# A change to a kernel

A Trainium2 kernel in raw Bass. Each change is traced through the code before it is run; then its result is given, and at the end why.

## The inputs

From the reference program:

~~~python
kernel_name = 'mk_macaron_d1_jaxref_r4_c7fbf4'
~~~

The reference program's inputs, by name, type and shape:

~~~text
L0_attn_hidden_states: float32 [8, 512, 256]
L0_attn_Wq: float32 [256, 256]
L0_attn_bq: float32 [256]
L0_attn_Wk: float32 [256, 256]
L0_attn_bk: float32 [256]
L0_attn_Wv: float32 [256, 256]
L0_attn_bv: float32 [256]
L0_ffn_gamma1: float32 [256]
L0_ffn_Wq: float32 [256, 256]
L0_ffn_bq: float32 [256]
L0_ffn_Wdown: float32 [256, 64]
L0_ffn_bdown: float32 [64]
L0_ffn_Wup: float32 [64, 512]
L0_ffn_bup: float32 [512]
L0_ffn_Wo: float32 [256, 256]
L0_ffn_bo: float32 [256]
L0_ffn_gamma2: float32 [256]
L0_ffn_Wg: float32 [256, 8]
L0_ffn_bg: float32 [8]
L0_ffn_We: float32 [8, 256, 256]
~~~

## The kernel

This version passes the check below. Parts that the changes do not touch are left out, as marked.

~~~python
from contextlib import ExitStack
import concourse.bass as bass
from concourse import mybir
F32 = mybir.dt.float32
F32R = mybir.dt.float32r
ALU = mybir.AluOpType
ACT = mybir.ActivationFunctionType
AX = mybir.AxisListType
P = 128
# ... lines 10 to 17 stand in the diff
    while live:
        live.sort(key=lambda x: x[2] / x[1])
# ... lines 20 to 25 left out
def ffn_plan(B, NT, KC, with_weights):
    plan = []
    put = lambda *piece: plan.append(piece)
# ... lines 29 to 36 left out
    def front(s):
# ... lines 38 to 42 left out
        for p in range(NT // 2):
            put("q", s, p)
            yield
            put("kv", s, p)
            yield
# ... lines 48 to 59 stand in the diff
                put("turn_probs", c - 1)
# ... lines 61 to 71 stand in the diff
            yield
        for k in range(KC):
            put("oT", s, k)
# ... lines 75 to 82 left out
        yield
        for k in range(KC):
# ... lines 85 to 92 stand in the diff
    def experts(s):
        for i in range(NT):
# ... lines 95 to 102 left out
    for step in range(B + 3):
# ... lines 104 to 113 left out
    plan = []
    put = lambda *piece: plan.append(piece)
# ... lines 116 to 156 left out
class Chain:
    def __init__(self, sem):
        self.sem, self.n = sem, 0
    def step(self, ins):
        self.n += 1
        ins.then_inc(self.sem, 1)
def macaron(nc, a, out):
    x_dram = a["L0_attn_hidden_states"]
    B, S, D = x_dram.shape
    NT = S // P
    KC = D // P
    L = a["L0_ffn_Wdown"].shape[1]
    E = a["L0_ffn_We"].shape[0]
# ... lines 170 to 181 stand in the diff
            return ctx.enter_context(nc.semaphore(name))
        def sbt(scope, name, shape, dt=F32):
            return scope.enter_context(nc.sbuf_tensor(name, shape, dt))
# ... lines 185 to 191 stand in the diff
        ones2 = sbt(ctx, "ones2", [P, P], F32R)
        wq = sbt(ctx, "wq", [P, 2, KC, D], F32R)
        wo = sbt(ctx, "wo", [P, 2, KC, D], F32R)
# ... lines 195 to 210 stand in the diff
        dve_own, act_own, pool_own = (Chain(sem(n)) for n in ("dve_own", "act_own", "pool_own"))
        s_const, s_pad, s_consts_dve, s_hi, s_lo = (sem(n) for n in ("s_const", "s_pad", "s_consts_dve", "s_hi", "s_lo"))
# ... lines 213 to 215 left out
        s_q, s_q_turned, s_kv, s_kv_turned = (sem(n) for n in ("s_q", "s_q_turned", "s_kv", "s_kv_turned"))
        s_kvx = {w: sem("s_kvx" + w) for w in "VPA"}
        (s_score, s_sub, s_exp, s_rc, s_pT, s_at, s_attend, s_on) = (
            sem(n) for n in ("s_score", "s_sub", "s_exp", "s_rc", "s_pT", "s_at", "s_attend", "s_on"))
# ... lines 220 to 227 stand in the diff
                             "a_vm", "a_v"))
        (a_score, a_max, a_shift, a_exp, a_total, a_inv, a_norm, a_values, a_ct, a_ctT, a_add) = (
            sem(n) for n in ("a_score", "a_max", "a_shift", "a_exp", "a_total", "a_inv", "a_norm",
                             "a_values", "a_ct", "a_ctT", "a_add"))
        def product(e, out_ap, terms, opened=False):
# ... lines 233 to 240 stand in the diff
        def ffn(tag):
            phase = 0 if tag == "a" else 1
            k0 = phase * B
            plan = ffn_plan(B, NT, KC, phase == 0)
            with ExitStack() as scope:
                def sb(name, shape, dt=F32):
                    return sbt(scope, f"{name}{tag}", shape, dt)
                raw = sb("bn_raw", [P, NT, 6])
                mv = [sb(f"mv{n}", [P, NT, 2]) for n in range(4)]
                rs = [sb(f"rs{n}", [P, 4, NT]) for n in range(4)]
# ... lines 251 to 265 stand in the diff
                xs2 = sb("xs2", [P, NT, D])
# ... lines 267 to 280 stand in the diff
                for n in (KC * 2 * L, KC * D, KC * D, 2 * D, NB):
                    ends.append(ends[-1] + n)
                raw_d = stage[:, ends[0]:ends[1]].rearrange("p (k r l) -> p k r l", k=KC, r=2)
# ... lines 284 to 286 left out
                raw_g = sb("raw_g", [P, KC, E])[:, :, :]
                raw_b = stage[0:2, ends[4]:ends[5]]
                bhi = h2[1][0:2, :, :, :].rearrange("p x k t -> p (x k t)").bitcast(F32)[:, 0:NB]
# ... lines 290 to 296 stand in the diff
                        return s_la_lo, job
                    if name == "q":
                        return s_q_turned, k + piece[2] + 1
                    if name == "kv":
                        return s_kv_turned, k + piece[2] + 1
                    if name == "scores":
                        return s_sub, c
                    if name == "turn_probs":
                        return s_at, c
# ... lines 306 to 327 stand in the diff
                        k = k0 + s
# ... lines 329 to 331 left out
                        if name == "hT":
                            kk = piece[2]
# ... lines 334 to 339 left out
                        elif name == "down":
# ... lines 341 to 343 left out
                            terms = [(wd[:, y_, kk, :], hT[:, x_, kk, :]) for kk in range(KC) for x_, y_ in THREE]
                            product(e, psum[:, b, :], terms).then_inc(s_down, 1)
                        elif name == "q":
                            p = piece[2]
# ... lines 348 to 354 stand in the diff
                        elif name == "kv":
                            p = piece[2]
                            if k == 0 and p == 0:
                                e.wait_ge(s_lo, 4)
# ... lines 359 to 402 stand in the diff
                                pr = 2 * s + i // 2
                                e.wait_ge(s_ot, 2 * k0 + pr + 1)
                                ins = e.transpose(psum[:, b, i * P:(i + 1) * P], ot[pr % 2][:, i % 2, kk * P:(kk + 1) * P],
                                                  ident[:, :])
                            ins.then_inc(s_oT, 1)
                        elif name == "wo":
                            p = piece[2]
# ... lines 410 to 416 stand in the diff
                        elif name == "h2T":
                            kk = piece[2]
                            e.wait_ge(s_xs2, k + 1)
                            for i in range(NT):
                                ins = e.transpose(psum[:, b, i * P:(i + 1) * P], xs2[:, i, kk * P:(kk + 1) * P], ident[:, :])
                            ins.then_inc(s_h2T, 1)
                        elif name == "gate":
# ... lines 424 to 441 stand in the diff
                                if (n - 3) % 2 == 0:
                                    e.wait_ge(s_ev, 4 * (ug // 4) + (ug % 4) // 2 * 2 + 2)
                                else:
                                    e.wait_ge(s_y, 4 * (ug // 4) + (ug % 4) // 2 * 2 + 2)
                            product(e, psum[:, u % 3, :], three(h2[s % 2], i, we[:, :, :, 2 * n:2 * n + 2, :])).then_inc(s_em, 1)
                def dve_program(e):
                    own = dve_own
                    def split_lo(dst_lo, src, dst_hi, load, count, hi):
                        e.wait_ge(load, count)
                        e.wait_ge(s_hi, hi)
# ... lines 452 to 459 stand in the diff
                    for piece in plan:
                        name, s = piece[0], piece[1] if len(piece) > 1 else 0
                        k = k0 + s
# ... lines 463 to 496 left out
                        elif name == "weights_early":
# ... lines 498 to 504 left out
                            e.tensor_tensor(bias[0:2, :], raw_b, bhi, ALU.subtract).then_inc(s_lo, 1)
                            split_lo(wu[:, 1], raw_u, wu[:, 0], l_wu, 32, 4)
                        elif name == "weights_late":
                            split_lo(wo[:, 1], raw_o, wo[:, 0], l_wo, 16, 5)
# ... lines 509 to 516 stand in the diff
                            e.scalar_tensor_tensor(out=hT[:, 1, kk, :], in0=psum[:, b, :], scalar=gam[:, 0, kk:kk + 1],
                                                   in1=hT[:, 0, kk, :].bitcast(F32), op0=ALU.mult,
                                                   op1=ALU.subtract).then_inc(s_hT_lo, 1)
                        elif name == "down":
                            up = slice(L, 2 * L)
                            e.wait_ge(s_la_hi, k + 1)
                            e.scalar_tensor_tensor(out=la[up, :], in0=psum[up, b, :], scalar=bdn[up, 0:1],
                                                   in1=la[up, :].bitcast(F32), op0=ALU.add, op1=ALU.subtract).then_inc(s_la_lo, 1)
                        elif name == "q":
# ... lines 526 to 542 stand in the diff
                                        kv[:, 0].rearrange("p b g d -> p g b d"))
                            e.transpose(kvc[n][:, :, 1, :].rearrange("p r h -> p h r"),
                                        kv[:, 1].rearrange("p b g d -> p d b g")).then_inc(s_kv_turned, 1)
# ... lines 546 to 582 stand in the diff
                            e.wait_ge(s_oT_hi, 2 * k + kk + 1)
                            e.tensor_tensor(oT[:, 1, kk, :], psum[:, b, :], oT[:, 0, kk, :].bitcast(F32),
                                            ALU.subtract).then_inc(s_oT_lo, 1)
# ... lines 586 to 591 left out
                        elif name == "half":
# ... lines 593 to 597 left out
                            e.scalar_tensor_tensor(out=xv, in0=x1[:, :, :].rearrange("p i d -> p (i d)"), scalar=0.5,
                                                   in1=xv, op0=ALU.mult, op1=ALU.add).then_inc(s_xh, 1)
                        elif name == "h2T":
                            kk = piece[2]
                            h = h2[s % 2]
                            e.wait_ge(s_h2_hi, 2 * k + kk + 1)
# ... lines 604 to 612 stand in the diff
                                            ALU.subtract).then_inc(s_gsub, 1)
                        elif name == "gate_softmax":
                            g = gate[s % 2]
                            e.wait_ge(s_gexp, k + 1)
# ... lines 617 to 626 left out
                        elif name == "expert" and piece[3] % 2 == 0:
# ... lines 628 to 631 left out
                            for w in range(2):
# ... lines 633 to 636 left out
                                e.scalar_tensor_tensor(out=xi, in0=psum[:, u % 3, w * D:(w + 1) * D],
# ... lines 638 to 658 stand in the diff
                    def split_hi(dst, src, load, count):
                        e.wait_ge(load, count)
                        e.activation(dst, src, ACT.Copy).then_inc(s_hi, 1)
                    if phase == 0:
                        e.preload_act_table_set("natural_log_exp_and_others")
                    for piece in plan:
                        name, s = piece[0], piece[1] if len(piece) > 1 else 0
                        k = k0 + s
                        b = bank_of.get(piece)
# ... lines 668 to 681 stand in the diff
                                e.wait_ge(l_gam1, 16)
                            if s:
                                e.wait_ge(s_kv, 2 * k)
                            e.wait_ge(s_hT, 2 * k + kk + 1)
                            e.activation(hT[:, 0, kk, :], psum[:, b, :], ACT.Copy, scale=gam[:, 0, kk:kk + 1]).then_inc(s_hT_hi, 1)
                        elif name == "down":
# ... lines 688 to 692 left out
                            e.activation(la[:, :], psum[:, b, :], ACT.Identity, bias=bdn[:, 0:1]).then_inc(s_la_hi, 1)
# ... lines 694 to 709 stand in the diff
                            if s:
                                e.wait_ge(s_wo, 2 * k)
                            e.wait_ge(s_oT, 2 * k + kk + 1)
                            e.activation(oT[:, 0, kk, :], psum[:, b, :], ACT.Copy).then_inc(s_oT_hi, 1)
# ... lines 714 to 726 left out
                        elif name == "h2T":
                            kk = piece[2]
                            if k == 0 and kk == 0:
                                e.wait_ge(l_gam2, 16)
                            if s >= 2:
                                e.wait_ge(s_em, 16 * (k - 1))
                            elif phase == 0:
                                e.wait_ge(s_lo, 3)
# ... lines 735 to 747 stand in the diff
                        elif name == "expert" and piece[3] % 2 == 1:
# ... lines 749 to 757 left out
                def pool_program(e):
                    own = pool_own
                    if phase == 0:
# ... lines 761 to 764 left out
                        own.step(e.memset(half_neg[:, :], -0.5))
                        e.memset(ones2f[:, :], 1.0).then_inc(s_const, 1)
# ... lines 767 to 775 stand in the diff
                        r, nm = rs[s % 4], negm[s % 4]
# ... lines 777 to 793 left out
                            expand(e, s, "P", lambda o, src, m_: e.tensor_scalar(o, src, m_, 1.0, ALU.mult, ALU.mult))
# ... lines 795 to 818 left out
                def sp_program(e):
                    if phase == 0:
# ... lines 821 to 826 left out
                        for r in range(2):
# ... lines 828 to 838 stand in the diff
                        e.dma_start(raw_o, a["L0_ffn_Wo"].rearrange("(k c) n -> c k n", c=P)).then_inc(l_wo, 16)
# ... lines 840 to 853 stand in the diff
                            e.dma_start(out[b].rearrange("(p i) d -> p i d", i=NT), X[:, b, :, :]).then_inc(s_out, 16)
                        e.wait_ge(s_out, 16 * B)
# ... lines 856 to 871 left out
        def attention():
# ... lines 873 to 876 left out
            with ExitStack() as scope:
                def sb(name, shape, dt=F32):
                    return sbt(scope, f"{name}_s", shape, dt)
# ... lines 880 to 885 left out
                hT = sb("hT", [P, 2, KC, S], F32R)
# ... lines 887 to 922 left out
                def pe_program(e):
                    for piece in plan:
                        name, bk = piece[0], bank_of.get(piece)
# ... lines 926 to 933 left out
                        elif name == "qk":
# ... lines 935 to 939 left out
                            terms = [(aw[w][:, y_, k, hg * P:(hg + 1) * P], hT[:, x_, k, :]) for k in range(KC) for x_, y_ in THREE]
                            product(e, psum[:, bk, :], terms).then_inc(a_qk, 1)
                        elif name == "v":
# ... lines 943 to 949 stand in the diff
                        elif name == "score":
                            u, half = piece[1:]
# ... lines 952 to 959 left out
                            for hg in range(NHG):
                                for j in (2 * half, 2 * half + 1):
                                    rows = slice(j * GD, (j + 1) * GD)
# ... lines 963 to 967 left out
                        elif name == "shift":
                            u, half = piece[1:]
# ... lines 970 to 1168 left out
    shape = arrays["in_L0_attn_hidden_states"].shape
# ... lines 1170 to 1173 left out
~~~

## The check

Each version is built for the chip and then run in the instruction-level simulator with its race detector on. The run must end, and the outputs must be finite and agree with the reference within bounds. A version can fail by a data race, a semaphore race, a deadlock, NaN or inf, wrong values, a read of memory that it has not written, or a refusal by the build. The simulator fills memory that was never written with NaN and refuses most reads of bytes that still belong to an earlier tile.

## Change 1, to the kernel above

~~~diff
--- before.py
+++ after.py
@@ -10,8 +10,8 @@
 BANK = 512
 LN_EPS = 1e-5
 RMS_EPS = 1e-6
-W_BACK, W_TOK, W_FRONT = 10, 22, 11
-EXPAND = "VPVAVPAA"
+W_BACK, W_TOK, W_FRONT = 9, 10, 11
+EXPAND = "VPAAVPAV"
 THREE = ((0, 0), (1, 0), (0, 1))
 def interleave(*lists):
     live = [[g, n, 0] for g, n in lists if g is not None]
@@ -48,12 +48,12 @@
         if s + 1 < B:
             yield from norm(s + 1)
     def tokens(s):
-        for c in range(4 * s, 4 * s + 4 if s < B else 4 * s + 1):
+        for c in range(2 * s, 2 * s + 2 if s < B else 2 * s + 1):
             if c == 0:
                 put("expand", 0)
-            if c < 4 * B:
+            if c < 2 * B:
                 put("scores", c)
-                if c == 0:
+                if c == 0 and with_weights:
                     put("split_experts")
                 yield
             if c:
@@ -61,11 +61,11 @@
                 yield
                 put("attend", c - 1)
             yield
-            if c + 1 < 4 * B:
+            if c + 1 < 2 * B:
                 put("expand", c + 1)
             yield
-            if c and c % 2 == 0:
-                put("turn_out", c // 2 - 1)
+            if c:
+                put("turn_out", c - 1)
             yield
     def back(s):
         while ("turn_out", 2 * s + 1) not in plan:
@@ -85,8 +85,6 @@
             put("h2T", s, k)
             yield
         put("gate", s)
-        yield
-        put("gateT", s)
         yield
         put("gate_softmax", s)
         yield
@@ -170,12 +168,13 @@
     H, HD = 16, D // 16
     G = 8
     GD = D // G
-    T8 = P // HD
+    T4 = P // HD // 2
     NR = 32
-    CR = NR // 2
+    HALF = P // 2
+    WIN = 3 * H
     HQ = P // GD
     NHG = G // HQ
-    assert S == BANK and KC == 2 and 2 * L == P and T8 == 8 and HD == 16 and HQ == 4
+    assert S == BANK and KC == 2 and 2 * L == P and T4 == 4 and HD == 16 and HQ == 4
     ctx = ExitStack()
     with ctx:
         def sem(name):
@@ -185,7 +184,8 @@
         psum = ctx.enter_context(nc.psum_tensor("psum", [P, 8, BANK], F32))
         X = sbt(ctx, "X", [P, B, NT, D])
         ident = sbt(ctx, "ident", [P, P])
-        mask8 = sbt(ctx, "mask8", [P, T8])
+        mask8 = sbt(ctx, "mask8", [P, 2 * T4])
+        mask4 = sbt(ctx, "mask4", [P, T4])
         half_neg = sbt(ctx, "half_neg", [P, 8])
         row1 = sbt(ctx, "row1", [2, 1])
         ones2f = sbt(ctx, "ones2f", [2, P])
@@ -195,16 +195,16 @@
         wd = sbt(ctx, "wd", [P, 2, KC, 2 * L], F32R)
         wu = sbt(ctx, "wu", [P, 2, 2 * D], F32R)
         wg = sbt(ctx, "wg", [P, 2, KC, E], F32R)
-        NB = 4 * BANK
-        BQ, BU, BO, BV = 0, BANK, 2 * BANK, 3 * BANK
+        we = sbt(ctx, "we", [P, 2, KC, E, D], F32R)
+        BQ, BU, BO, BV, BG = (0, D), (D, 2 * D), (3 * D, D), (4 * D, D), (5 * D, E)
+        NB = 5 * D + E
         bias = sbt(ctx, "bias", [P, NB], F32R)
         gam = sbt(ctx, "gam", [P, 2, KC])
         bdn = sbt(ctx, "bdn", [P, 1])
-        bgate = sbt(ctx, "bgate", [E, 1])
         abq = sbt(ctx, "abq", [P, 2, KC])
         l_x = [sem(f"l_x{b}") for b in range(B)]
         l_wd, l_gam1, l_bdn, l_wq, l_bias, l_wu = (sem("l_" + n) for n in ("wd", "gam1", "bdn", "wq", "bias", "wu"))
-        l_wo, l_wg, l_gam2, l_bgate, l_abq = (sem("l_" + n) for n in ("wo", "wg", "gam2", "bgate", "abq"))
+        l_wo, l_wg, l_gam2, l_abq = (sem("l_" + n) for n in ("wo", "wg", "gam2", "abq"))
         l_we = [sem(f"l_we{k}") for k in range(KC)]
         l_aw = [sem(f"l_aw{n}") for n in range(3)]
         s_out = sem("s_out")
@@ -220,8 +220,8 @@
         s_onT, s_ot = sem("s_onT"), sem("s_ot")
         (s_oT, s_oT_hi, s_oT_lo, s_x1p, s_wo, s_x1, s_sq, s_ms, s_rms2, s_xh, s_xs2) = (
             sem(n) for n in ("s_oT", "s_oT_hi", "s_oT_lo", "s_x1p", "s_wo", "s_x1", "s_sq", "s_ms", "s_rms2", "s_xh", "s_xs2"))
-        (s_h2T, s_h2_hi, s_h2_lo, s_gl, s_gT, s_gTT, s_gsub, s_gexp, s_gate) = (
-            sem(n) for n in ("s_h2T", "s_h2_hi", "s_h2_lo", "s_gl", "s_gT", "s_gTT", "s_gsub", "s_gexp", "s_gate"))
+        (s_h2T, s_h2_hi, s_h2_lo, s_gl, s_gsub, s_gexp, s_gate) = (
+            sem(n) for n in ("s_h2T", "s_h2_hi", "s_h2_lo", "s_gl", "s_gsub", "s_gexp", "s_gate"))
         s_em, s_ev, s_y, s_xi = (sem(n) for n in ("s_em", "s_ev", "s_y", "s_xi"))
         (a_stat, a_rstd, a_xs, a_hT, a_hT_hi, a_hT_lo, a_qk, a_part, a_vm, a_v) = (
             sem(n) for n in ("a_stat", "a_rstd", "a_xs", "a_hT", "a_hT_hi", "a_hT_lo", "a_qk", "a_part",
@@ -233,8 +233,10 @@
             for n, (l, r) in enumerate(terms):
                 ins = e.matmul(out_ap, l, r, start=(n == 0 and not opened), stop=(n == len(terms) - 1), skip_group_check=opened)
             return ins
-        def open_with_bias(e, bank, at):
-            e.matmul(psum[:, bank, :], ones2[:, :], bias[:, at:at + BANK], start=True, stop=False, skip_group_check=True)
+        def open_with_bias(e, bank, at, times):
+            lo, n = at
+            e.matmul(psum[:, bank, 0:times * n].rearrange("p (t n) -> p t n", t=times), ones2[:, :],
+                     bias[:, lo:lo + n].unsqueeze(1).to_broadcast([P, times, n]), start=True, stop=False, skip_group_check=True)
         def three(hl, i, w):
             cols = slice(i * P, (i + 1) * P)
             return [(hl[:, x, k, cols], w[:, y, k]) for k in range(KC) for x, y in THREE]
@@ -251,15 +253,15 @@
                 xs = sb("xs", [P, NT, D])
                 hT = sb("hT", [P, 2, KC, S], F32R)
                 la = sb("la", [P, S], F32R)
-                qc = [sb(f"qc{n}", [P, NR * H + H]) for n in range(3)]
+                qc = [sb(f"qc{n}", [P, NR // 2, WIN]) for n in range(3)]
                 kvc = [sb(f"kvc{n}", [P, NR, 2, HD]) for n in range(3)]
-                kvx = [sb(f"kvx{n}", [P, CR, 2, T8, HD]) for n in range(2)]
+                kvx = [sb(f"kvx{n}", [P, NR, 2, T4, HD]) for n in range(2)]
                 ex = [sb(f"ex{n}", [P, BANK]) for n in range(2)]
                 mx = [sb(f"mx{n}", [P, NR]) for n in range(2)]
                 sm = [sb(f"sm{n}", [P, NR]) for n in range(2)]
                 rc = [sb(f"rc{n}", [P, NR]) for n in range(3)]
-                at = [sb(f"at{n}", [P, CR * H + H]) for n in range(2)]
-                on = [sb(f"on{n}", [P, BANK]) for n in range(2)]
+                at = [sb(f"at{n}", [P, NR // 2, WIN]) for n in range(2)]
+                on = sb("on", [P, BANK])
                 ot = [sb(f"ot{n}", [P, 2, D]) for n in range(2)]
                 oT = sb("oT", [P, 2, KC, S], F32R)
                 x1 = sb("x1", [P, NT, D])
@@ -267,14 +269,12 @@
                 ssq = [sb(f"ssq{n}", [P, NT]) for n in range(2)]
                 rms = [sb(f"rms{n}", [P, NT]) for n in range(2)]
                 h2 = [sb(f"h2{n}", [P, 2, KC, S], F32R) for n in range(2)]
-                gT = sb("gT", [E, S])
                 gl = sb("gl", [P, NT, E])
                 gs = sb("gs", [P, 3, NT])
                 gate = [sb(f"gate{n}", [P, NT, E]) for n in range(2)]
                 y = sb("y", [P, 4, D])
-                we = sb("we", [P, 2, KC, E, D], F32R)
                 negm = [sb(f"negm{n}", [P, 2, NT]) for n in range(4)]
-                we_raw = [kvx[1][:, k * CR // KC:(k + 1) * CR // KC].rearrange("p r w t d -> p (r w t d)").rearrange(
+                we_raw = [kvx[1][:, k * NR // KC:(k + 1) * NR // KC].rearrange("p r w t d -> p (r w t d)").rearrange(
                     "p (e n) -> p e n", e=E) for k in range(KC)]
                 stage = kvx[0][:, :, :, :, :].rearrange("p r w t d -> p (r w t d)")
                 ends = [0]
@@ -290,7 +290,7 @@
                 def freed_by(piece):
                     name, n = piece[0], piece[1]
                     k, job = 2 * (k0 + n), k0 + n + 1
-                    c, pr = 4 * k0 + n + 1, 2 * k0 + n + 1
+                    c = 2 * k0 + n + 1
                     if name == "hT":
                         return s_hT_lo, k + piece[2] + 1
                     if name == "down":
@@ -306,22 +306,33 @@
                     if name == "attend":
                         return s_on, c
                     if name == "turn_out":
-                        return s_ot, pr
+                        return s_ot, c
                     if name == "oT":
                         return s_oT_lo, k + piece[2] + 1
                     if name == "wo":
                         return s_x1, k + piece[2] + 1
                     if name == "h2T":
                         return s_h2_lo, k + piece[2] + 1
-                    if name == "gate":
-                        return s_gT, job
                     return s_gsub, job
-                ring = [p for p in plan if p[0] in ("hT", "down", "q", "scores", "turn_probs", "attend", "oT", "wo", "h2T",
-                                                    "gate", "gateT")]
+                ring = [p for p in plan if p[0] in ("hT", "down", "q", "turn_probs", "turn_out", "oT", "wo", "h2T",
+                                                    "gate")]
                 bank_of = {p: 5 + (n + 1) % 3 for n, p in enumerate(ring)}
                 before = {p: freed_by(ring[n - 3]) for n, p in enumerate(ring) if n >= 3}
-                wide = [p for p in plan if p[0] in ("kv", "turn_out")]
+                wide = [p for p in plan if p[0] in ("kv", "scores", "attend")]
                 before |= {p: freed_by(wide[n - 1]) for n, p in enumerate(wide) if n >= 1}
+                def windows(e, left, right, w):
+                    for turn in range(2):
+                        for a in range(2):
+                            for half in range(2):
+                                for j in range(4):
+                                    for u in range(2):
+                                        rows, bank = slice(u * HALF, (u + 1) * HALF), u ^ turn
+                                        pi = 4 * (2 * bank + a) + j
+                                        ins = e.matmul(psum[32 * j:32 * j + 32, 3 + bank, a * P + u * HALF:a * P + (u + 1) * HALF],
+                                                       left[rows, pi, half * H:half * H + 2 * H],
+                                                       right[rows, 2 * pi + half, w, :, :],
+                                                       start=(half == 0), stop=(half == 1), skip_group_check=True)
+                    return ins
                 def pe_program(e):
                     for piece in plan:
                         name, s = piece[0], piece[1] if len(piece) > 1 else 0
@@ -348,7 +359,7 @@
                             if k == 0 and p == 0:
                                 e.wait_ge(s_consts_dve, 3)
                                 e.wait_ge(s_lo, 3)
-                            open_with_bias(e, b, BQ)
+                            open_with_bias(e, b, BQ, 2)
                             for i in (2 * p, 2 * p + 1):
                                 ins = product(e, psum[:, b, (i % 2) * D:(i % 2 + 1) * D], three(hT, i, wq), True)
                             ins.then_inc(s_q, 1)
@@ -359,44 +370,32 @@
                             e.wait_ge(s_la_lo, k + 1)
                             for i in (2 * p, 2 * p + 1):
                                 terms = [(la[:, i * P:(i + 1) * P], wu[:, y_, :]) for y_ in (0, 1)]
-                                open_with_bias(e, 3 + i % 2, BU)
+                                open_with_bias(e, 3 + i % 2, BU, 1)
                                 ins = product(e, psum[:, 3 + i % 2, :], terms, True)
                             ins.then_inc(s_kv, 1)
                         elif name == "scores":
-                            c, cg, pr, half = s, 4 * k0 + s, s // 2, s % 2
+                            c, cg = s, 2 * k0 + s
                             if c == 0:
                                 e.wait_ge(s_pad, 5 * (phase + 1))
                             for w in "VPA":
                                 e.wait_ge(s_kvx[w], cg + 1)
-                            q, kx = qc[pr % 3], kvx[c % 2]
-                            for r in range(CR):
-                                j, a4 = r % 4, r // 4
-                                at0 = (half * CR + r) * H
-                                ins = e.matmul(psum[32 * j:32 * j + 32, b, a4 * P:(a4 + 1) * P], q[:, at0:at0 + 32],
-                                               kx[:, r, 0, :, :], start=True, stop=True)
-                            ins.then_inc(s_score, 1)
+                            windows(e, qc[c % 3], kvx[c % 2], 0).then_inc(s_score, 1)
                         elif name == "turn_probs":
-                            c, cg = s, 4 * k0 + s
+                            c, cg = s, 2 * k0 + s
                             e.wait_ge(s_exp, cg + 1)
                             for a4 in range(4):
                                 ins = e.transpose(psum[:, b, a4 * P:(a4 + 1) * P], ex[c % 2][:, a4 * P:(a4 + 1) * P], ident[:, :])
                             ins.then_inc(s_pT, 1)
                         elif name == "attend":
-                            c, cg = s, 4 * k0 + s
+                            c, cg = s, 2 * k0 + s
                             e.wait_ge(s_at, cg + 1)
-                            for r in range(CR):
-                                j, a4 = r % 4, r // 4
-                                ins = e.matmul(psum[32 * j:32 * j + 32, b, a4 * P:(a4 + 1) * P],
-                                               at[c % 2][:, r * H:r * H + 32], kvx[c % 2][:, r, 1, :, :], start=True, stop=True)
-                            ins.then_inc(s_attend, 1)
+                            windows(e, at[c % 2], kvx[c % 2], 1).then_inc(s_attend, 1)
                         elif name == "turn_out":
-                            pr, prg = s, 2 * k0 + s
-                            for half in range(2):
-                                e.wait_ge(s_on, 2 * prg + half + 1)
-                                for a4 in range(4):
-                                    ins = e.transpose(psum[:, 3 + half, a4 * P:(a4 + 1) * P],
-                                                      on[half][:, a4 * P:(a4 + 1) * P], ident[:, :])
-                                ins.then_inc(s_onT, 1)
+                            c, cg = s, 2 * k0 + s
+                            e.wait_ge(s_on, cg + 1)
+                            for a4 in range(4):
+                                ins = e.transpose(psum[:, b, a4 * P:(a4 + 1) * P], on[:, a4 * P:(a4 + 1) * P], ident[:, :])
+                            ins.then_inc(s_onT, 1)
                         elif name == "oT":
                             kk = piece[2]
                             for i in range(NT):
@@ -410,7 +409,7 @@
                             if k == 0 and p == 0:
                                 e.wait_ge(s_lo, 5)
                             e.wait_ge(s_oT_lo, 2 * k + 2)
-                            open_with_bias(e, b, BO)
+                            open_with_bias(e, b, BO, 2)
                             for i in (2 * p, 2 * p + 1):
                                 ins = product(e, psum[:, b, (i % 2) * D:(i % 2 + 1) * D], three(oT, i, wo), True)
                             ins.then_inc(s_wo, 1)
@@ -424,18 +423,15 @@
                             if k == 0:
                                 e.wait_ge(s_lo, 6)
                             e.wait_ge(s_h2_lo, 2 * k + 2)
-                            terms = [(wg[:, y_, kk, :], h2[s % 2][:, x_, kk, :]) for kk in range(KC) for x_, y_ in THREE]
-                            product(e, psum[0:E, b, :], terms).then_inc(s_gl, 1)
-                        elif name == "gateT":
-                            e.wait_ge(s_gT, k + 1)
+                            open_with_bias(e, b, BG, NT)
                             for i in range(NT):
-                                ins = e.transpose(psum[:, b, i * E:(i + 1) * E], gT[:, i * P:(i + 1) * P], ident[0:E, 0:E])
-                            ins.then_inc(s_gTT, 1)
+                                ins = product(e, psum[:, b, i * E:(i + 1) * E], three(h2[s % 2], i, wg), True)
+                            ins.then_inc(s_gl, 1)
                         elif name == "expert":
                             i, n = piece[2], piece[3]
                             u = 16 * s + 4 * i + n
                             if s == 0 and i == 0 and n == 0:
-                                e.wait_ge(s_lo, 8 if phase == 0 else 13)
+                                e.wait_ge(s_lo, 8)
                             e.wait_ge(s_h2_lo, 2 * k + 2)
                             if u >= 3:
                                 ug = 16 * k0 + u - 3
@@ -452,8 +448,9 @@
                         e.tensor_tensor(dst_lo, src, dst_hi.bitcast(F32), ALU.subtract).then_inc(s_lo, 1)
                     if phase == 0:
                         e.wait_ge(s_const, 1)
-                        e.tensor_reduce(mask8[:, :], ident[:, :].rearrange("p (t c) -> p t c", t=T8), AX.X,
-                                        ALU.add).then_inc(s_consts_dve, 1)
+                        own.step(e.tensor_reduce(mask8[:, :], ident[:, :].rearrange("p (t c) -> p t c", c=HD), AX.X, ALU.add))
+                        e.wait_ge(own.sem, own.n)
+                        e.tensor_tensor(mask4[:, :], mask8[:, 0:T4], mask8[:, T4:], ALU.add).then_inc(s_consts_dve, 1)
                         e.tensor_copy(row1[:, :], ident[0:2, 1:2]).then_inc(s_consts_dve, 1)
                         e.wait_ge(s_const, 3)
                         e.tensor_copy(ones2[0:2, :], ones2f[:, :]).then_inc(s_consts_dve, 1)
@@ -509,8 +506,7 @@
                             split_lo(wg[:, 1], raw_g, wg[:, 0], l_wg, 16, 6)
                         elif name == "split_experts":
                             for kk in range(KC):
-                                split_lo(we[:, 1, kk], we_raw[kk], we[:, 0, kk], l_we[kk], 16 * (phase + 1),
-                                         (7 if phase == 0 else 12) + kk)
+                                split_lo(we[:, 1, kk], we_raw[kk], we[:, 0, kk], l_we[kk], 16, 7 + kk)
                         elif name == "hT":
                             kk = piece[2]
                             e.wait_ge(s_hT_hi, 2 * k + kk + 1)
@@ -526,17 +522,17 @@
                             p = piece[2]
                             n = (2 * s + p) % 3
                             if 2 * s + p >= 3:
-                                e.wait_ge(s_score, 2 * (2 * k + p - 3) + 2)
+                                e.wait_ge(s_score, 2 * k + p - 2)
                             e.wait_ge(s_q, 2 * k + p + 1)
                             src = psum[:, b, :].rearrange("p (b h d) -> p h b d", b=2, h=H)
-                            dst = qc[n][:, 0:NR * H].rearrange("p (r h) -> p h r", h=H)
-                            e.transpose(dst, src).then_inc(s_q_turned, 1)
+                            wide_q = qc[n][:, :, :].rearrange("p r (e h) -> p h r e", h=H)
+                            e.transpose(wide_q[:, :, :, 0:3:2], src).then_inc(s_q_turned, 1)
                         elif name == "kv":
                             p = piece[2]
                             n = (2 * s + p) % 3
                             if 2 * s + p >= 3:
                                 for w in "VPA":
-                                    e.wait_ge(s_kvx[w], 2 * (2 * k + p - 3) + 2)
+                                    e.wait_ge(s_kvx[w], 2 * k + p - 2)
                             e.wait_ge(s_kv, 2 * k + p + 1)
                             kv = psum[:, 3:5, :].rearrange("p b (g w d) -> p w b g d", w=2, d=HD)
                             e.transpose(kvc[n][:, :, 0, :].rearrange("p r h -> p h r"),
@@ -546,37 +542,38 @@
                         elif name == "expand":
                             expand(e, s, "V", lambda o, src, m_: e.tensor_scalar(o, src, m_, None, ALU.mult))
                         elif name == "scores":
-                            c, cg = s, 4 * k0 + s
+                            c, cg = s, 2 * k0 + s
                             e_, m_, s_, r_ = ex[c % 2], mx[c % 2], sm[c % 2], rc[c % 3]
-                            ps = psum[:, b, :].rearrange("p (t g) -> p t g", g=H)
-                            ev = e_[:, :].rearrange("p (t g) -> p t g", g=H)
+                            ps = psum[:, 3:5, 0:BANK // 2].rearrange("p u (t g) -> p u t g", g=H)
+                            mu = m_[:, :].rearrange("p (u t) -> p u t", u=2)
                             e.wait_ge(s_score, cg + 1)
-                            own.step(e.tensor_reduce(m_[:, :], ps, AX.X, ALU.max))
+                            own.step(e.tensor_reduce(mu, ps, AX.X, ALU.max))
                             if c >= 2:
                                 e.wait_ge(s_pT, cg - 1)
                             e.wait_ge(own.sem, own.n)
-                            e.tensor_tensor(ev, ps, m_[:, :].unsqueeze(2).to_broadcast([P, NR, H]), ALU.subtract).then_inc(s_sub, 1)
+                            e.tensor_tensor(e_[:, :].rearrange("p (u t g) -> p u t g", u=2, g=H), ps,
+                                            mu.unsqueeze(3).to_broadcast([P, 2, NR // 2, H]), ALU.subtract).then_inc(s_sub, 1)
                             e.wait_ge(s_exp, cg + 1)
-                            own.step(e.tensor_reduce(s_[:, :], ev, AX.X, ALU.add))
+                            own.step(e.tensor_reduce(s_[:, :], e_[:, :].rearrange("p (t g) -> p t g", g=H), AX.X, ALU.add))
                             e.wait_ge(own.sem, own.n)
                             e.reciprocal(r_[:, :], s_[:, :]).then_inc(s_rc, 1)
                         elif name == "attend":
-                            c, cg = s, 4 * k0 + s
-                            ps = psum[:, b, :].rearrange("p (t d) -> p t d", d=HD)
-                            ov = on[c % 2][:, :].rearrange("p (t d) -> p t d", d=HD)
-                            if c >= 2:
-                                e.wait_ge(s_onT, cg - 1)
+                            c, cg = s, 2 * k0 + s
+                            ps = psum[:, 3:5, 0:BANK // 2].rearrange("p u (t d) -> p u t d", d=HD)
+                            ru = rc[c % 3][:, :].rearrange("p (u t) -> p u t", u=2)
+                            if c:
+                                e.wait_ge(s_onT, cg)
                             e.wait_ge(s_rc, cg + 1)
                             e.wait_ge(s_attend, cg + 1)
-                            e.tensor_tensor(ov, ps, rc[c % 3][:, :].unsqueeze(2).to_broadcast([P, NR, HD]),
-                                            ALU.mult).then_inc(s_on, 1)
+                            e.tensor_tensor(on[:, :].rearrange("p (u t d) -> p u t d", u=2, d=HD), ps,
+                                            ru.unsqueeze(3).to_broadcast([P, 2, NR // 2, HD]), ALU.mult).then_inc(s_on, 1)
                         elif name == "turn_out":
-                            pr, prg = s, 2 * k0 + s
-                            if pr >= 2:
-                                e.wait_ge(s_oT, 2 * (prg // 2 - 1) + 2)
-                            e.wait_ge(s_onT, 2 * prg + 2)
-                            src = psum[:, 3:5, :].rearrange("p w (r h) -> p h (w r)", h=32)[:, 0:H, :]
-                            dst = ot[pr % 2][:, :, :].rearrange("p b (h d) -> p h b d", h=H)
+                            c, cg = s, 2 * k0 + s
+                            if c >= 2:
+                                e.wait_ge(s_oT, 2 * (cg // 2 - 1) + 2)
+                            e.wait_ge(s_onT, cg + 1)
+                            src = psum[:, b, :].rearrange("p (r h) -> p h r", h=H)
+                            dst = ot[c % 2][:, :, :].rearrange("p b (h d) -> p h b d", h=H)
                             e.transpose(dst, src).then_inc(s_ot, 1)
                         elif name == "oT":
                             kk = piece[2]
@@ -604,9 +601,9 @@
                             e.scalar_tensor_tensor(out=h[:, 1, kk, :], in0=psum[:, b, :], scalar=gam[:, 1, kk:kk + 1],
                                                    in1=h[:, 0, kk, :].bitcast(F32), op0=ALU.mult,
                                                    op1=ALU.subtract).then_inc(s_h2_lo, 1)
-                        elif name == "gateT":
+                        elif name == "gate":
                             pg = psum[:, b, 0:NT * E].rearrange("p (i e) -> p i e", e=E)
-                            e.wait_ge(s_gTT, k + 1)
+                            e.wait_ge(s_gl, k + 1)
                             own.step(e.tensor_reduce(gs[:, 0, :], pg, AX.X, ALU.max))
                             e.wait_ge(own.sem, own.n)
                             e.tensor_tensor(gl[:, :, :], pg, gs[:, 0, :].unsqueeze(2).to_broadcast([P, NT, E]),
@@ -638,21 +635,21 @@
                                                        scalar=gate[s % 2][:, i, 2 * n + w:2 * n + w + 1], in1=xi,
                                                        op0=ALU.mult, op1=ALU.add).then_inc(s_ev, 1)
                 def expand(e, c, who, emit):
-                    cg, pr, half = 4 * k0 + c, c // 2, c % 2
-                    src = kvc[pr % 3][:, half * CR:(half + 1) * CR, :, :].rearrange("p r w d -> p (r w) d")
-                    dst = kvx[c % 2][:, :, :, :, :].rearrange("p r w t d -> p (r w) t d")
+                    cg = 2 * k0 + c
                     if c == 0:
                         e.wait_ge(s_consts_dve, 1)
                         e.wait_ge(s_lo, 6)
                     elif c == 1:
-                        e.wait_ge(s_lo, 8 if phase == 0 else 13)
+                        e.wait_ge(s_lo, 8)
                     else:
                         e.wait_ge(s_attend, cg - 1)
-                    e.wait_ge(s_q_turned, 2 * k0 + pr + 1)
-                    e.wait_ge(s_kv_turned, 2 * k0 + pr + 1)
-                    for t8 in range(T8):
-                        if EXPAND[t8] == who:
-                            ins = emit(dst[:, :, t8, :], src, mask8[:, t8:t8 + 1])
+                    e.wait_ge(s_q_turned, cg + 1)
+                    e.wait_ge(s_kv_turned, cg + 1)
+                    for n, owner in enumerate(EXPAND):
+                        if owner == who:
+                            rows, t4 = slice(n // T4 * NR // 2, (n // T4 + 1) * NR // 2), n % T4
+                            ins = emit(kvx[c % 2][:, rows, :, t4, :].rearrange("p r w d -> p (r w) d"),
+                                       kvc[c % 3][:, rows, :, :].rearrange("p r w d -> p (r w) d"), mask4[:, t4:t4 + 1])
                     ins.then_inc(s_kvx[who], 1)
                 def act_program(e):
                     own = act_own
@@ -668,14 +665,14 @@
                         if name == "weights_early":
                             split_hi(wd[:, 0], raw_d.rearrange("p k r l -> p k (r l)"), l_wd, 32)
                             split_hi(wq[:, 0], raw_q, l_wq, 16)
-                            split_hi(bhi.bitcast(F32R), raw_b, l_bias, 224)
+                            split_hi(bhi.bitcast(F32R), raw_b, l_bias, 160)
                             split_hi(wu[:, 0], raw_u, l_wu, 32)
                         elif name == "weights_late":
                             split_hi(wo[:, 0], raw_o, l_wo, 16)
                             split_hi(wg[:, 0], raw_g, l_wg, 16)
                         elif name == "split_experts":
                             for kk in range(KC):
-                                split_hi(we[:, 0, kk], we_raw[kk], l_we[kk], 16 * (phase + 1))
+                                split_hi(we[:, 0, kk], we_raw[kk], l_we[kk], 16)
                         elif name == "hT":
                             kk = piece[2]
                             if k == 0 and kk == 0:
@@ -694,16 +691,16 @@
                         elif name == "expand":
                             expand(e, s, "A", lambda o, src, m_: e.activation(o, src, ACT.Copy, scale=m_))
                         elif name == "scores":
-                            c, cg = s, 4 * k0 + s
+                            c, cg = s, 2 * k0 + s
                             e.wait_ge(s_sub, cg + 1)
                             e.activation(ex[c % 2][:, :], ex[c % 2][:, :], ACT.Exp, scale=float(HD) ** -0.5).then_inc(s_exp, 1)
                         elif name == "turn_probs":
-                            c, cg = s, 4 * k0 + s
+                            c, cg = s, 2 * k0 + s
                             if c >= 2:
                                 e.wait_ge(s_attend, cg - 1)
                             e.wait_ge(s_pT, cg + 1)
-                            src = psum[:, b, :].rearrange("p (r h) -> p r h", h=32)[:, :, 0:H]
-                            dst = at[c % 2][:, 0:CR * H].rearrange("p (r h) -> p r h", h=H)
+                            src = psum[:, b, :].rearrange("p (r e h) -> p r e h", e=2, h=H)
+                            dst = at[c % 2][:, :, :].rearrange("p r (e h) -> p r e h", h=H)[:, :, 0:3:2, :]
                             e.activation(dst, src, ACT.Copy).then_inc(s_at, 1)
                         elif name == "oT":
                             kk = piece[2]
@@ -735,13 +732,6 @@
                             e.wait_ge(s_h2T, 2 * k + kk + 1)
                             e.activation(h2[s % 2][:, 0, kk, :], psum[:, b, :], ACT.Copy,
                                          scale=gam[:, 1, kk:kk + 1]).then_inc(s_h2_hi, 1)
-                        elif name == "gate":
-                            if k == 0:
-                                e.wait_ge(l_bgate, 16)
-                            if s:
-                                e.wait_ge(s_gTT, k)
-                            e.wait_ge(s_gl, k + 1)
-                            e.activation(gT[:, :], psum[0:E, b, :], ACT.Identity, bias=bgate[:, 0:1]).then_inc(s_gT, 1)
                         elif name == "gate_softmax":
                             e.wait_ge(s_gsub, k + 1)
                             e.activation(gl[:, :, :], gl[:, :, :], ACT.Exp).then_inc(s_gexp, 1)
@@ -767,9 +757,9 @@
                         e.memset(ones2[:, :].bitcast(F32), 0.0).then_inc(s_const, 1)
                         e.memset(bias[:, :].bitcast(F32), 0.0).then_inc(s_const, 1)
                     for q in qc:
-                        e.memset(q[:, NR * H:], 0.0).then_inc(s_pad, 1)
+                        e.memset(q[:, :, H:2 * H], 0.0).then_inc(s_pad, 1)
                     for q in at:
-                        e.memset(q[:, CR * H:], 0.0).then_inc(s_pad, 1)
+                        e.memset(q[:, :, H:2 * H], 0.0).then_inc(s_pad, 1)
                     for piece in plan:
                         name, s = piece[0], piece[1] if len(piece) > 1 else 0
                         k = k0 + s
@@ -828,11 +818,10 @@
                             e.dma_start(bdn[r * L:(r + 1) * L, :],
                                         a["L0_ffn_bdown"].rearrange("(n o) -> n o", o=1)).then_inc(l_bdn, 16)
                         e.dma_start(raw_q, a["L0_ffn_Wq"].rearrange("(k c) n -> c k n", c=P)).then_inc(l_wq, 16)
-                        for at_, name in ((BQ, "L0_ffn_bq"), (BQ + D, "L0_ffn_bq"), (BU, "L0_ffn_bup"), (BO, "L0_ffn_bo"),
-                                          (BO + D, "L0_ffn_bo"), (BV, "L0_attn_bv"), (BV + D, "L0_attn_bv")):
+                        for (lo, n), name in ((BQ, "L0_ffn_bq"), (BU, "L0_ffn_bup"), (BO, "L0_ffn_bo"), (BV, "L0_attn_bv"),
+                                              (BG, "L0_ffn_bg")):
                             for r in range(2):
-                                e.dma_start(raw_b[r:r + 1, at_:at_ + a[name].shape[0]],
-                                            a[name].rearrange("(o n) -> o n", o=1)).then_inc(l_bias, 16)
+                                e.dma_start(raw_b[r:r + 1, lo:lo + n], a[name].rearrange("(o n) -> o n", o=1)).then_inc(l_bias, 16)
                         for r in range(2):
                             e.dma_start(raw_u[r * L:(r + 1) * L, :], a["L0_ffn_Wup"]).then_inc(l_wu, 16)
                         load_x(e, 1)
@@ -840,14 +829,13 @@
                         e.dma_start(raw_g, a["L0_ffn_Wg"].rearrange("(k c) n -> c k n", c=P)).then_inc(l_wg, 16)
                         e.dma_start(gam[:, 1, :], a["L0_ffn_gamma2"].rearrange("(k c) -> c k", c=P),
                                     allow_slow_non_contiguous=True).then_inc(l_gam2, 16)
-                        e.dma_start(bgate[:, :], a["L0_ffn_bg"].rearrange("(n o) -> n o", o=1)).then_inc(l_bgate, 16)
                         for n, name in enumerate(("L0_attn_bq", "L0_attn_bk")):
                             e.dma_start(abq[:, n, :], a[name].rearrange("(k c) -> c k", c=P),
                                         allow_slow_non_contiguous=True).then_inc(l_abq, 16)
                         for b in range(2, B):
                             load_x(e, b)
-                    for k in range(KC):
-                        e.dma_start(we_raw[k], a["L0_ffn_We"][:, k * P:(k + 1) * P, :].rearrange("e c n -> c e n")).then_inc(l_we[k], 16)
+                        for k in range(KC):
+                            e.dma_start(we_raw[k], a["L0_ffn_We"][:, k * P:(k + 1) * P, :].rearrange("e c n -> c e n")).then_inc(l_we[k], 16)
                     if phase == 1:
                         for b in range(B):
                             e.wait_ge(s_xi, 4 * (k0 + b) + 4)
@@ -943,7 +931,7 @@
                             b, n = piece[1:]
                             if b == 0 and n == 0:
                                 e.wait_ge(s_lo, 11)
-                            open_with_bias(e, bk, BV)
+                            open_with_bias(e, bk, BV, 2)
                             for c, i in enumerate(tiles_of[n]):
                                 ins = product(e, psum[:, bk, c * D:(c + 1) * D], three(hT, i, aw[2]), True)
                             ins.then_inc(a_vm, 1)
~~~

### Trace

1. Hunks in order.
- Weights and `EXPAND` change. `tokens` runs 2 chunks per sample, `turn_out` is per chunk, `gateT` goes, and `split_experts` runs only with weights.
- `T4`, `HALF`, `WIN` and `mask4` appear. `we` moves to `ctx`. `bias` shrinks to 5*D+E and gains `BG`. The semaphores `s_gT`, `s_gTT`, `l_bgate` go.
- `open_with_bias` broadcasts its bias. `qc` and `at` become [P,16,48], `kvx` becomes [P,32,2,4,16], and `on` is single.
- `ring` gains `turn_out` and loses `scores`, `attend` and `gateT`. `wide` is `kv`, `scores`, `attend`. `windows` is new.
- PE, DVE, ACT, Pool and SP follow with new counts, APs and DMAs.

2. Constants. `we_raw` is half of `kvx[1]`: 4096/2 = 2048 = E*256, so E = 8. BQ=0..256, BU=256..768, BO=768..1024, BV=1024..1280, BG=1280..1288, and NB=1288. These do not overlap. `stage` needs 256+512+512+512+1288 = 3080 of 4096. `bhi` takes 1288 of the 2048 columns of `h2[1]`. The DMAs into `raw_b` are 5 names*2 rows*16 = 160, the new `split_hi(..., l_bias, 160)`.

3. Data layout of q. The DVE 32x32 transpose sends token 32k+r, tile b, element d to partition 32k+16b+d. The destination `wide_q[:, :, :, 0:3:2]` is (h, pair, e) with steps 1, 48, 32. Stream element r lands in pair r//2, slot 0 or 2. Slot 1 is the pad `q[:, :, H:2 * H]`. Size is 16*16*2 = 512 on both sides, with three free dims.

4. Does `windows` multiply the right things? For half 0 the left window is columns 0:32 = [even r, zeros]. For half 1 it is 16:48 = [zeros, odd r]. Right is `right[rows, 2*pi+half, w]`, 4*16 = 64 columns, matching the 64 output columns. `mask4` is 1 where the 16-partition group modulo 4 is t4, so within 64 rows it is block diagonal. Row 32j+16half+h of bank 3+bank gets r = 2*pi+half. Columns a*128+u*64 run over 0..255, and all 128 rows are covered, so no unwritten PSUM is read by `psum[:, 3:5, 0:BANK // 2]`.

5. Do the start flags destroy a partial sum? The Trainium skill (PSUM page) says a first matmul clears bits over the whole bank in each written quadrant. For turn 0, a 0, j 0, u 0: half 0 starts in bank 3, quadrant 0. Before its half 1 come j=1..3 (other quadrants) and u=1 (bank 4). Nothing starts in bank 3, quadrant 0. For a=1 the earlier group is finished and only its bits clear. Middle trip turn 1, u=0 goes to bank 4 at columns 0:64, while turn 0 put u=1 there at 64:128; disjoint. The sums survive.

6. Can two row tiles meet in a bank? u=0 is rows 0-63, u=1 rows 64-127. Inside a turn they use different banks. At the turn change the last pair is j=3 and the next is j=0, so another quadrant. The same quadrant returns to the other row tile eight instructions later. The skill places the measured collision at one bank × quadrant; its quoted guide states it per bank, so the seam keeps a small residual risk.

7. Softmax and return path. `mu` is [P,2,16] in (bank, a/u/t4) order, and `rc` uses the same order in `attend`. `turn_probs` transposes block a4=(bank,a): column a4*128+32j+16half+h = 16r+h. ACT writes slots 0 and 2 of pair r//2. In attend, partition (u,t4,g) meets `kvx[..., 1]`, whose partitions are (k,b,g); group 4u+t4 = 2k+b agrees. `turn_out` reads `"p (r h) -> p h r"` and transposes back to token 32k+r. Values agree.

8. Expand. `n // T4 * NR // 2` gives 0 for n=0..3 and 16 for n=4..7. Owners: V 0,4,7; P 1,5; A 2,3,6; all eight pieces are covered. The (r w) merge has steps 128 and 64, so it is regular. `mask4` is written after `e.wait_ge(own.sem, own.n)` and raises `s_consts_dve` to 1, which `expand(0)` awaits.

9. Reuse waits. q for c=3 (s=1,p=1, k=1): `2*k+p-2` = 1, the scores of chunk 0, correct. kv is likewise. `expand(c)` for c=2 waits `s_attend` ≥ 1. `ex` for c=2 waits `s_pT` ≥ 1. `at` waits `s_attend` cg-1. Single `on`: attend c waits `s_onT` ≥ cg, all earlier turns done; one increment per chunk matches. `ot` for c=2: `2*(1-1)+2` = 2, both oT of sample 0. `rc` and `mx` stay on DVE. The phase 1 base is 2*k0 = 2B, the number of increments phase 0 made.

10. Deadlock by plan order? Tokens yield 5 times per chunk, 10 per sample. `expand(2s+2)` is emitted at 8/10. Front's visible segments put kv(s+1,0) about fifth of 11, earlier; lines 38-42 are unseen. `turn_out(2s-1)` appears after 4/10, back then puts both oT near 4/9, before `turn_out(2s)` at 9/10. DVE's wait on `s_oT` is therefore met. Within a chunk, scores c, turn_probs c-1, attend c-1, expand c+1, turn_out c-1 each wait only on earlier pieces.

11. Bank release. `turn_out` in the ring is freed by `s_ot, c`; scores by `s_sub`; attend by `s_on`; gate by `s_gsub`. Each follows the last PSUM reader. kv uses banks 3 and 4, serial with scores and attend.

12. Gate. `open_with_bias(e, b, BG, NT)` writes 32 columns with start, then products of 8 columns accumulate (`opened` True). `three` gives [P,8] operands. DVE waits `s_gl`. The removed ACT step only moved the transposed logits. `gl` reuse is guarded by DVE's wait on `own.sem` and `s_gexp`.

13. Weights. `s_lo` runs 1..4, 5, 6, 7, 8 and then attention's 9..11, matching the kept `s_lo, 11`. Phase 1 no longer loads `we`, and its waits on 8 are already met. `we` in `ctx` keeps its data through attention.

14. Space. In ffn: qc +2880, at +3968, on -2048, gT -2048, bias -3040, mask4 and gate small: near zero. Attention now carries 32768 bytes more, less about 3040. Its buffers (lines 887-922) are left out, so that total cannot be formed. The ffn scope besides `we` holds well over 100 KiB, which attention may use.

15. Pads. Five memsets per phase match `5 * (phase + 1)`, and PE waits before the first window.

16. Weighing: no visible line fails. The riskiest new access is the accumulation in `windows` sharing banks 3 and 4; it is closed by `bank = u ^ turn` and the half-outside-j order. Residual risk lies in attention's unseen space and the row-tile seam. A pass is forecast.

Verdict before the run: it passes the check (chance of passing: 79 in 100).

### Result

The version failed with a data race.

~~~text
PsumBankConflict: PSUM bank conflict (core 0): PE WRITE(psum) and the earlier PE WRITE(psum) both use PSUM bank 4, partitions 0-31, and nothing orders them: the earlier instruction is PE instruction #78 and engine PE is only synchronized with PE instructions through #52. PSUM collision: two Tensor Engine matmuls from different row tiles (stationary operands at SBUF partitions 64 and 0, tiling mode 64x32) write the same PSUM bank quadrant (partitions 0-31 and 0-31) without ordering. The PE array runs different row tiles of one tiling mode concurrently; on trn2 this is NRT error 1004 (PSUM_COLLISION) at 4 or more fp32 columns per matmul and silently wrong sums at 1-2 columns.
Prior Instruction I-147 :  PE Matmult out=[dt.float32@psum_set+2240:[[4096, 32], [1, 64]]] in=[dt.float32@kvx0a_set+265344:[[4096, 64], [1, 64]], dt.float32@qc0a_set+49744:[[768, 64], [1, 32]]] start_tensor_calc=False stop_tensor_calc=True tile_size=(64, 32) tile_position=(64, 0) 
Current Instruction I-154 :  PE Matmult out=[dt.float32@psum_set+2048:[[4096, 32], [1, 64]]] in=[dt.float32@kvx0a_set+2048:[[4096, 64], [1, 64]], dt.float32@qc0a_set+384:[[768, 64], [1, 32]]] start_tensor_calc=True stop_tensor_calc=False tile_size=(64, 32) tile_position=(0, 0) 
~~~

## Trying a fix

The message sets I-147 and I-154 against each other in bank 4, partitions 0-31. I-147 is the last j = 0 write of turn 0: a = 1, half = 1, u = 1, stationary rows 64-127, output columns 192-255. Six matmuls for j = 1 to 3 follow. I-154 then opens turn 1 with u = 0, rows 0-63, columns 0-63 of that bank. The line `u ^ turn` swaps the row tiles between the banks with no wait; step 6 took the distance for enough, but queue order does not order row tiles. Bank 3 has the same seam. This repair completes turn 0 before turn 1 starts. One wait inside `windows` serves both `scores` and `attend` and leaves the layouts alone; calls are already separated by `s_sub` and `s_on`.

~~~diff
--- before.py
+++ after.py
@@ -209,5 +209,5 @@
         l_aw = [sem(f"l_aw{n}") for n in range(3)]
         s_out = sem("s_out")
-        dve_own, act_own, pool_own = (Chain(sem(n)) for n in ("dve_own", "act_own", "pool_own"))
+        dve_own, act_own, pool_own, pe_own = (Chain(sem(n)) for n in ("dve_own", "act_own", "pool_own", "pe_own"))
         s_const, s_pad, s_consts_dve, s_hi, s_lo = (sem(n) for n in ("s_const", "s_pad", "s_consts_dve", "s_hi", "s_lo"))
         (s_stat, s_rstd, s_var2, s_rms1, s_rs, s_xs) = (sem(n) for n in ("s_stat", "s_rstd", "s_var2", "s_rms1", "s_rs", "s_xs"))
@@ -323,4 +323,7 @@
                 def windows(e, left, right, w):
                     for turn in range(2):
+                        if turn:
+                            pe_own.step(ins)
+                            e.wait_ge(pe_own.sem, pe_own.n)
                         for a in range(2):
                             for half in range(2):
~~~

The last matmul of turn 0 raises `pe_own`, and PE waits for it before the first matmul of turn 1. Matmuls complete in order, so all sixteen writes into each bank are then ordered, and within a turn each bank has one row tile. The chain keeps counting over both phases, and its increment precedes its wait, so no deadlock arises. One semaphore is added where several were removed. The run stopped early, so a later fault may still be hidden. Chance of passing: 85 in 100.

The patched version passed the check.

The run confirms that one wait per `windows` call satisfies the check for both banks and both callers, and that no later fault stops it; the patched version was not run on a chip. The patch cures the fault: matmuls of different row tiles are now ordered by a completion count. It gives up overlap between the turns, for all four quadrants at once. The "sixteen writes into each bank" of the try are those of one turn; a whole call makes thirty-two. The change's layouts stay. No other printed place shows the slip.

## Why change 1 failed

The deciding rule is on the Trainium skill's PSUM page. Two TensorE writes from different row tiles of one tiling mode into one bank × quadrant collide if they run at the same time, so software must order them, and a different address does not help.

Before the change, `scores` and `attend` took all 128 partitions as the stationary operand, so there was one row tile and queue order was enough.

The chip hazard is real by that page: 64 columns exceeds the 4 at which error 1004 was measured. Whether these two matmuls actually overlap on a chip was not tested.

The trace in hindsight. Step 6 reached the right place and closed it wrongly. It checked only the adjacent pair at the seam, "the last pair is j=3 and the next is j=0", then let distance stand for order: "eight instructions later". The distance for the reported pair is seven, and no number of matmuls in between orders two row tiles. It had cited the bank × quadrant rule that forbids this, yet called what was left "a small residual risk". A search of the loop for a `wait_ge` would have found none.

Step 5 set out the clash in plain numbers (turn 1, u=0 in bank 4, where turn 0 put u=1) and settled only the sums, by disjoint columns. That does not prevent a collision.

Step 16 then named `bank = u ^ turn` as what closes the risk. That line separates the row tiles within a turn and brings them together across the turns; the patched version keeps it and adds the wait that it needs.

Step 10 miscounts as well: chunk 0 skips the yield under `if c:`, so `tokens` yields 4 times there and 9 in sample 0. Step 12 says that the removed ACT step "only moved the transposed logits", but it also added `bgate`, which the bias at `BG` now supplies. Neither slip affects the failure.

To carry over. When a change splits matmuls over row tiles, list for every PSUM bank × quadrant which stationary start partitions write it across the whole loop. If two of one tiling mode differ, require a wait or an explicit drain that completes the earlier before the later; neither disjoint columns nor several intervening matmuls is an order.
